# Causal attention with layer norm, then codebook-quantised gated feed-forward

A Trainium2 kernel in raw Bass, and a series of changes to it. Each change is traced through the code, then its result is given.

The attention phase runs 8 batches of 32 heads. In each step PE issues one head's scores, transposes an earlier head's probabilities and multiplies a still earlier head's by its values. Between these, PE runs tasks from `FILL` for the neighbouring batches in two alternating `ps_x` banks, and ACT and DVE empty those banks, those of qk and aT tasks into high and low halves for split-precision products. The feed-forward phase walks 7 pairs of hidden tiles in 4 chunks. While one pair is used, ACT and DVE rebuild the next pair's weights from codes, with seven lines evaluated on ACT and joined by minimum and maximum on DVE, into the other half of `wt_hi` and `wt_lo`. Within each phase, counting semaphores awaited by each engine in its own program order are the ordering between engines.

## The inputs

The reference program's inputs, by name, type and shape:

~~~text
L0_attn_x: float32 [8, 256, 512]
L0_attn_Wq: float32 [512, 512]
L0_attn_bq: float32 [512]
L0_attn_Wk: float32 [512, 512]
L0_attn_bk: float32 [512]
L0_attn_Wv: float32 [512, 512]
L0_attn_bv: float32 [512]
L0_attn_Wo: float32 [512, 512]
L0_attn_bo: float32 [512]
L0_ffn_gate_q: int32 [1792, 512]
L0_ffn_gate_absmax: float32 [14336]
L0_ffn_up_q: int32 [1792, 512]
L0_ffn_up_absmax: float32 [14336]
L0_ffn_down_q: int32 [512, 1792]
L0_ffn_down_absmax: float32 [14336]
~~~

## The kernel

This version passes the check below. Parts that the changes do not touch are left out, as marked.

~~~python
from contextlib import ExitStack
import numpy as np
import concourse.bass as bass
from concourse import mybir
ALU = mybir.AluOpType
ACT = mybir.ActivationFunctionType
AX_X = mybir.AxisListType.X
F32 = mybir.dt.float32
F32R = mybir.dt.float32r
F16 = mybir.dt.float16
BF16 = mybir.dt.bfloat16
P = 128
B, L, D, H = 8, 256, 512, 32
HD = D // H
M = 1792
KT = D // P
QT = L // P
TILES = B * QT
PAIRS = H // 2
GROUPS = H // 4
CAUSAL = P + L
VW = 3 * HD + 1
VS = VW + 1
PSCALE = 2048.0
BIG = 1.0e30
EPS = 1e-5
MT = M // P
MPAIRS = MT // 2
CHUNK = 4 * P
CHUNKS = TILES // 4
UNITS = 6
LEFT = [(0.30380722880363464, 1.1266505718231201), (0.1301555633544922, 0.12570475041866302),
        (0.09966795146465302, 0.01456246618181467)]
LEFT_LAST = 0.09105003625154495
RIGHT = [(0.08134990185499191, -0.0017695986898615956), (0.0918029397726059, -0.0292965117841959),
         (0.12190717458724976, -0.16882602870464325), (0.2770431637763977, -1.2163453102111816)]
LINES = LEFT + RIGHT
ZERO_CODE = 7.0
FILL = {s: [] for s in range(H)}
for n, task in enumerate([("qk", 0, 2), ("qk", 1, 2), ("qk", 2, 2), ("qk", 3, 2), ("o", 0, 0), ("o", 0, 1),
                          ("qk", 4, 2), ("qk", 5, 2), ("o", 1, 0), ("o", 1, 1), ("qk", 6, 2), ("qk", 7, 2),
                          ("v", 0, 0), ("v", 0, 1), ("v", 1, 0), ("v", 1, 1)]):
    FILL[min(2 * n + 1, 30)].append(task)
FILL[4] += [("aT", 0, 2), ("aT", 1, 2)]
for g in range(PAIRS):
    FILL[4 + 2 * g if g < PAIRS - 3 else 31].append(("stack", g, 2))
def tasks_of(first, last):
    steps, flat = {}, []
    for s in range(H):
        steps[s] = []
        for kind, n, half in FILL[s]:
            if (kind in ("aT", "o") and first) or (kind in ("qk", "stack", "v") and last):
                continue
            if half != 1:
                flat.append((kind, n))
            steps[s].append((kind, n, half, flat.index((kind, n))))
    return steps, flat
def attention_phase(nc, y, ident, x_t, x_tok, w_t, b_qk, b_v, b_o):
    with ExitStack() as ctx:
        def sb(name, shape, dt):
            return ctx.enter_context(nc.sbuf_tensor(name, shape, dt))
        def sem(name):
            return ctx.enter_context(nc.semaphore(name))
# ... lines 64 to 93 left out
        ps_s = [ctx.enter_context(nc.psum_tensor(f"ps_s{i}", [P, 512], F32)) for i in range(2)]
        ps_t = [ctx.enter_context(nc.psum_tensor(f"ps_t{i}", [P, 512], F32)) for i in range(2)]
        ps_o = [ctx.enter_context(nc.psum_tensor(f"ps_o{i}", [P, 512], F32)) for i in range(2)]
        ps_x = [ctx.enter_context(nc.psum_tensor(f"ps_x{i}", [P, 512], F32)) for i in range(2)]
# ... lines 98 to 111 left out
        scores_done, masked_done, probs_done = sem("scores_done"), sem("masked_done"), sem("probs_done")
        pt_done, pt_hi_done, pt_lo_done = sem("pt_done"), sem("pt_hi_done"), sem("pt_lo_done")
        pv_done, o_inv_done, o_sum_done, att_done = sem("pv_done"), sem("o_inv_done"), sem("o_sum_done"), sem("att_done")
        at_done, at_hi_done, at_lo_done = sem("at_done"), sem("at_hi_done"), sem("at_lo_done")
        o_done, bo_added, z_done = sem("o_done"), sem("bo_added"), sem("z_done")
        stats_done, moments_done, rs_done, x1_done = sem("stats_done"), sem("moments_done"), sem("rs_done"), sem("x1_done")
        pool_step = sem("pool_step")
        stage = y[:].rearrange("p (w k n) -> p w k n", w=4, k=KT)
        def w_scale(w):
            return -1.0 / 4.0 if w == 0 else 1.0
        def evacuated(kind, n, b):
            return {"qk": (qk_lo_done, 8 * (b + 1) + n + 1), "stack": (stack_copied, 16 * (b + 1) + n + 1),
                    "v": (v_summed, 2 * (b + 1) + n + 1), "aT": (at_lo_done, 2 * (b - 1) + n + 1),
                    "o": (z_done, 2 * (b - 1) + n + 1)}[kind]
        START = [("qk", n) for n in range(4)]
        for f in range(KT):
            START += [("stack", g) for g in range(4 * f, 4 * f + 4)]
            START += [("qk", n) for n in (2 * f + 4, 2 * f + 5) if n < 2 * KT]
        START += [("v", t) for t in range(QT)]
        block = ctx.enter_context(nc.Block())
        @block.sync
        def _(sp):
            sp.dma_start(x_in[:], x_t[0]).then_inc(x_loaded, 16)
            for w in range(4):
                sp.dma_start(stage[:, w], w_t[w]).then_inc(w_loaded[w], 16)
                if w == 0:
                    sp.dma_start(bqk[:], b_qk).then_inc(b_loaded, 16)
                    sp.dma_start(bv[:], b_v.to_broadcast([P, D])).then_inc(b_loaded, 16)
                    sp.dma_start(bo[:], b_o.to_broadcast([P, D])).then_inc(b_loaded, 16)
            sp.wait_ge(x_lo_done, 1)
            sp.dma_start(x_in[:], x_t[1]).then_inc(x_loaded, 16)
            sp.wait_ge(w_lo_done, 4)
            sp.dma_start(y[:].rearrange("p (t n) -> p t n", t=TILES), x_tok).then_inc(tok_loaded, 16)
            with sp.Fori(2, B) as b:
                sp.wait_ge(x_lo_done, b)
                sp.dma_start(x_in[:], x_t[bass.ds(b, 1)].rearrange("a p k n -> p (a k) n")).then_inc(x_loaded, 16)
# ... lines 148 to 196 left out
            def batch(b, par, first, last):
                for s in range(H):
                    if s == 0:
                        add_bo(b)
                    if s == 2 and not first:
                        normalise_heads(b - 1, GROUPS - 1)
                    if s >= 6 and s % 4 == 2:
                        normalise_heads(b, (s - 6) // 4)
                    if s == 13 and not first:
                        root(b - 1, 0)
                    if s == 21 and not first:
                        root(b - 1, 1)
                    if s in (27, 31) and not last:
                        v_rest_step(b + 1, 1 - par, (s - 27) // 4)
# ... lines 211 to 222 left out
        def _(act):
            def split_x(b):
                act.wait_ge(x_loaded, 16 * b + 16)
                if not (isinstance(b, int) and b == 0):
                    act.wait_ge(v_done, 2 * b)
                nc.scalar.activation(x_hi[:], x_in[:], ACT.Copy).then_inc(x_hi_done, 1)
            def evacuate(kind, n, bank, b, par):
                if kind == "qk":
                    f, w = n // 2, n % 2
                    act.wait_ge(qk_done, 8 * b + n + 1)
                    if not (isinstance(b, int) and b == 0 and f < 2):
                        act.wait_ge(stack_done, 16 * b + 4 * (f - 2) + 4)
                    nc.scalar.activation(qk_hi[:, f % 2, w], ps_x[bank][:, 0:L], ACT.Identity,
                                         bias=bqk[:, KT * w + f:KT * w + f + 1]).then_inc(qk_hi_done, 1)
                elif kind == "stack":
                    act.wait_ge(stack_done, 16 * b + n + 1)
                    nc.scalar.activation(stack[:, n], ps_x[bank][:], ACT.Copy).then_inc(stack_copied, 1)
                elif kind == "v":
                    act.wait_ge(v_summed, 2 * b + n + 1)
                    nc.scalar.activation(v_parts[:, par, n, :, 0:HD], v_sum[:].rearrange("p (h d) -> p h d", h=H),
                                         ACT.Copy).then_inc(v1_done, 1)
                elif kind == "aT":
                    act.wait_ge(at_done, 2 * b + n + 1)
                    nc.scalar.activation(at_hi[:, n], ps_x[bank][:], ACT.Copy).then_inc(at_hi_done, 1)
            def v2_step(b, par, t):
                act.wait_ge(v_rest_done, 2 * b + t + 1)
                nc.scalar.activation(v_parts[:, par, t, :, HD:2 * HD], v_rest[:].rearrange("p (h d) -> p h d", h=H),
                                     ACT.Copy).then_inc(v2_done, 1)
            def high_halves(head):
                act.wait_ge(pt_done, head + 1)
                if not (isinstance(head, int) and head < 2):
                    act.wait_ge(pv_done, head - 1)
                return nc.scalar.activation
            def batch(b, par, first, last):
                steps, flat = tasks_of(first, last)
                for s in range(H):
                    act.wait_ge(masked_done, 32 * b + s + 1)
                    if not (first and s < 2):
                        act.wait_ge(pt_done, 32 * b + s - 1)
                    for t, cols in ((0, slice(0, P)), (1, slice(P, CAUSAL))):
                        last_exp = nc.scalar.activation(probs[:, s % 2, cols], masked[:, s % 2, cols], ACT.Exp,
                                                        bias=low[:, s % 2, t:t + 1], scale=-1.0)
                    last_exp.then_inc(probs_done, 1)
                    if not (first and s == 0):
                        high_halves(32 * b + s - 1)(pt_hi[:, (s - 1) % 2], ps_t[(s - 1) % 2][:, 0:CAUSAL], ACT.Copy,
                                                    scale=PSCALE).then_inc(pt_hi_done, 1)
                    if s == 0 and not last:
                        split_x(b + 1)
                    for kind, n, half_, k in steps[s]:
                        if half_:
                            evacuate(kind, n, k % 2, b - 1 if kind in ("aT", "o") else b + 1,
                                     1 - par)
                    if s in (27, 31) and not last:
                        v2_step(b + 1, 1 - par, (s - 27) // 4)
            for w in range(4):
                act.wait_ge(w_loaded[w], 16)
                nc.scalar.activation(w_hi[:, w], stage[:, w], ACT.Copy, scale=w_scale(w)).then_inc(w_hi_done, 1)
                if w == 0:
                    split_x(0)
                    act.wait_ge(b_loaded, 48)
                    nc.scalar.activation(bqk[:, 0:KT], bqk[:, 0:KT], ACT.Copy, scale=w_scale(0)).then_inc(bq_done, 1)
            act.wait_ge(bq_done, 1)
            act.wait_ge(ones_done, 1)
            for k, (kind, n) in enumerate(START):
                evacuate(kind, n, k % 2, 0, 0)
                if kind == "v":
# ... lines 289 to 293 left out
            batch(B - 1, 1, False, True)
            high_halves(32 * B - 1)(pt_hi[:, 1], ps_t[1][:, 0:CAUSAL], ACT.Copy, scale=PSCALE).then_inc(pt_hi_done, 1)
            for t in range(QT):
                evacuate("aT", t, t, B - 1, 0)
        @block.vector
        def _(dve):
            heads = dve.alloc_register("heads")
            dve.reg_mov(heads, 0)
            def split_x(b):
                dve.wait_ge(x_hi_done, b + 1)
                nc.vector.tensor_tensor(x_lo[:], x_in[:], x_hi[:].bitcast(F32), ALU.subtract).then_inc(x_lo_done, 1)
            def evacuate(kind, n, bank, b):
                if kind == "qk":
                    f, w = n // 2, n % 2
                    dve.wait_ge(qk_hi_done, 8 * b + n + 1)
                    nc.vector.scalar_tensor_tensor(
                        qk_lo[:, f % 2, w], ps_x[bank][:, 0:L], bqk[:, KT * w + f:KT * w + f + 1],
                        qk_hi[:, f % 2, w].bitcast(F32), ALU.add, ALU.subtract).then_inc(qk_lo_done, 1)
                elif kind == "v":
                    dve.wait_ge(v_done, 2 * b + n + 1)
                    if not (isinstance(b, int) and b == 0 and n == 0):
                        dve.wait_ge(v_rest_done, 2 * b + n)
                    nc.vector.tensor_tensor(v_sum[:], ps_x[bank][:], bv[:], ALU.add).then_inc(v_summed, 1)
                elif kind == "aT":
                    dve.wait_ge(at_hi_done, 2 * b + n + 1)
                    nc.vector.tensor_tensor(at_lo[:, n], ps_x[bank][:], at_hi[:, n].bitcast(F32),
                                            ALU.subtract).then_inc(at_lo_done, 1)
                elif kind == "o":
                    dve.wait_ge(o_done, 2 * b + n + 1)
                    dve.wait_ge(bo_added, 2 * b + n + 1)
                    cols = y[:, bass.ds((2 * b + n) * D, D)]
                    nc.vector.tensor_tensor(cols, ps_x[bank][:], cols, ALU.add).then_inc(z_done, 1)
            def layernorm(b, t, stage_):
                cols = y[:, bass.ds((2 * b + t) * D, D)]
                if stage_ == 0:
                    dve.wait_ge(tok_loaded, 16)
                    dve.wait_ge(z_done, 2 * b + t + 1)
                    nc.vector.bn_stats(stats[:], cols).then_inc(stats_done, 1)
                elif stage_ == 1:
                    dve.wait_ge(tok_loaded, 16)
                    dve.wait_ge(stats_done, 2 * b + t + 1)
                    nc.vector.bn_aggr(moments[:], stats[:]).then_inc(moments_done, 1)
                else:
                    dve.wait_ge(rs_done, 2 * b + t + 1)
                    nc.vector.tensor_scalar(cols, cols, moments[:, 0:1], rs[:, 3:4], ALU.subtract,
                                            ALU.mult).then_inc(x1_done, 1)
            def sum_heads(b, g):
# ... lines 341 to 345 left out
                nc.vector.tensor_reduce(o_sum[:], out[:, :, 0:3 * HD].rearrange("p h (c d) -> p h d c", c=3),
                                        axis=AX_X, op=ALU.add).then_inc(o_sum_done, 1)
            def low_halves(head, ring):
                dve.wait_ge(pt_hi_done, head + 1)
                nc.vector.scalar_tensor_tensor(pt_lo[:, ring], ps_t[ring][:, 0:CAUSAL], PSCALE, pt_hi[:, ring],
                                               ALU.mult, ALU.subtract).then_inc(pt_lo_done, 1)
            def batch(b, par, first, last):
                steps, flat = tasks_of(first, last)
                for s in range(H):
                    dve.reg_add(heads, heads, 1)
                    dve.wait_ge(mask_done, 1)
                    dve.wait_ge(scores_done, heads)
                    for t, cols, part in ((0, slice(0, P), slice(P, L)), (1, slice(P, CAUSAL), slice(0, L))):
                        last_min = nc.vector.tensor_tensor_reduce(
                            out=masked[:, s % 2, cols], in0=ps_s[s % 2][:, cols], in1=mask[:, part], scale=1.0,
                            scalar=3.0e38, op0=ALU.add, op1=ALU.min, accum_out=low[:, s % 2, t:t + 1])
                    last_min.then_inc(masked_done, 1)
                    if not (first and s == 0):
                        low_halves(32 * b + s - 1, (s - 1) % 2)
                    if s == 0 and not last:
                        split_x(b + 1)
                    if s == 2 and not first:
                        sum_heads(b - 1, GROUPS - 1)
                    if s >= 6 and s % 4 == 2:
                        sum_heads(b, (s - 6) // 4)
                    for kind, n, half_, k in steps[s]:
                        if half_:
                            evacuate(kind, n, k % 2, b - 1 if kind in ("aT", "o") else b + 1)
                    if s in (12, 13, 15) and not first:
                        layernorm(b - 1, 0, {12: 0, 13: 1, 15: 2}[s])
                    if s in (20, 21, 23) and not first:
                        layernorm(b - 1, 1, {20: 0, 21: 1, 23: 2}[s])
            for w in range(4):
                dve.wait_ge(w_hi_done, w + 1)
                nc.vector.scalar_tensor_tensor(
                    w_lo[:, w].rearrange("p k n -> p (k n)"), stage[:, w].rearrange("p k n -> p (k n)"), w_scale(w),
                    w_hi[:, w].rearrange("p k n -> p (k n)").bitcast(F32), ALU.mult, ALU.subtract,
                ).then_inc(w_lo_done, 1)
                if w == 0:
                    split_x(0)
            dve.wait_ge(bq_done, 1)
            for k, (kind, n) in enumerate(START):
                evacuate(kind, n, k % 2, 0)
            batch(0, 0, True, False)
# ... lines 390 to 392 left out
            batch(B - 1, 1, False, True)
            low_halves(32 * B - 1, 1)
            sum_heads(B - 1, GROUPS - 1)
            for t in range(QT):
                evacuate("aT", t, t, B - 1)
            for t in range(QT):
# ... lines 399 to 402 left out
        def _(pe):
            def products(out, parts, first, last):
# ... lines 405 to 407 left out
                return done
            def task(kind, n, half_, bank, b, b_of):
                out = ps_x[bank]
                first, last = {0: (0, 6), 1: (6, 12), 2: (0, 12)}[half_]
                if kind == "qk":
                    f, w = n // 2, n % 2
                    pe.wait_ge(x_lo_done, b_of + 1)
                    cols = slice(f * P, (f + 1) * P)
                    products(out[:, 0:L], [(w_hi[:, w, k, cols], w_lo[:, w, k, cols], x_hi[:, k], x_lo[:, k])
                                           for k in range(KT)], first, last).then_inc(qk_done, 1)
                elif kind == "stack":
                    f, pair = n // 4, n % 4
                    pe.wait_ge(qk_lo_done, 8 * b_of + 2 * f + 2)
                    for w in range(2):
                        half_out = out[:, w * L:(w + 1) * L]
                        nc.tensor.matmul(half_out, sel[:, 2 * w, pair], qk_hi[:, f % 2, w], start=True, stop=False)
                        done = nc.tensor.matmul(half_out, sel[:, 2 * w + 1, pair], qk_lo[:, f % 2, w],
                                                start=False, stop=True)
                    done.then_inc(stack_done, 1)
                elif kind == "v":
                    rows = slice(n * P, (n + 1) * P)
                    done = products(out[:], [(x_hi[:, k, rows], x_lo[:, k, rows], w_hi[:, 2, k], w_lo[:, 2, k])
                                             for k in range(KT)], first, last)
                    if half_:
                        done.then_inc(v_done, 1)
                elif kind == "aT":
                    pe.wait_ge(att_done, 8 * b_of + 8)
                    for f in range(KT):
                        done = nc.tensor.transpose(out[:, f * P:(f + 1) * P], att[:, n, f * P:(f + 1) * P], ident[:])
                    done.then_inc(at_done, 1)
                elif kind == "o":
                    pe.wait_ge(at_lo_done, 2 * b_of + n + 1)
                    done = products(out[:], [(at_hi[:, n, f * P:(f + 1) * P], at_lo[:, n, f * P:(f + 1) * P],
                                              w_hi[:, 3, f], w_lo[:, 3, f]) for f in range(KT)], first, last)
                    if half_:
                        done.then_inc(o_done, 1)
            def transpose_probs(head, ring):
                pe.wait_ge(probs_done, head + 1)
                if not (isinstance(head, int) and head < 2):
                    pe.wait_ge(pt_lo_done, head - 1)
                for c in range(3):
                    done = nc.tensor.transpose(ps_t[ring][:, c * P:(c + 1) * P], probs[:, ring, c * P:(c + 1) * P],
                                               ident[:])
                done.then_inc(pt_done, 1)
            def values(b, par, h):
                ring, g, j = h % 2, h // 4, h % 4
                pe.wait_ge(pt_lo_done, 32 * b + h + 1)
                if h == 0:
                    pe.wait_ge(v3_done, 2 * b + 2)
                if j == 0 and not (isinstance(b, int) and b == 0 and g < 2):
                    pe.wait_ge(o_sum_done, 8 * b + g - 1)
                for t, blocks in ((0, ((0, 0),)), (1, ((1, 0), (2, 1)))):
                    out = ps_o[g % 2][:, (4 * t + j) * VS:(4 * t + j) * VS + VW]
                    todo = [(pt, c, k) for c, k in blocks for pt in (pt_hi, pt_lo)]
                    for n, (pt, c, k) in enumerate(todo):
                        done = nc.tensor.matmul(out, pt[:, ring, c * P:(c + 1) * P], v_parts[:, par, k, h],
                                                start=n == 0, stop=n == len(todo) - 1)
                done.then_inc(pv_done, 1)
            def fill(tasks, flat, b, first):
                for kind, n, half_, k in tasks:
                    if half_ != 1:
                        if k >= 2:
                            pe.wait_ge(*evacuated(*flat[k - 2], b))
                        else:
                            pe.wait_ge(*last_evacuated(b, k, first))
                    task(kind, n, half_, k % 2, b, b - 1 if kind in ("aT", "o") else b + 1)
            def batch(b, par, first, last):
                steps, flat = tasks_of(first, last)
                for s in range(H):
                    g, rows = s // 2, slice(64 * (s % 2), 64 * (s % 2) + 64)
                    if s % 2 == 0:
                        pe.wait_ge(stack_copied, 16 * b + g + 1)
                    if not (first and s < 2):
                        pe.wait_ge(masked_done, 32 * b + s - 1)
                    for t in range(QT):
                        done = nc.tensor.matmul(ps_s[s % 2][:, t * P:t * P + (t + 1) * P],
                                                stack[rows, g, t * P:(t + 1) * P],
                                                stack[rows, g, L:L + (t + 1) * P], start=True, stop=True)
                    done.then_inc(scores_done, 1)
                    fill(steps[s][:2], flat, b, first)
                    if not (first and s == 0):
                        transpose_probs(32 * b + s - 1, (s - 1) % 2)
                    if not (first and s < 2):
                        if s < 2:
                            values(b - 1, 1 - par, H - 2 + s)
                        else:
                            values(b, par, s - 2)
                    fill(steps[s][2:], flat, b, first)
            def last_evacuated(b, k, first):
                kind, n = (START if first else tasks_of(False, False)[1])[-2:][k]
                return evacuated(kind, n, b - 1)
            pe.wait_ge(sel_done, 32)
            pe.wait_ge(ident_done, 1)
            pe.wait_ge(w_lo_done, 2)
            for k, (kind, n) in enumerate(START):
                if kind == "v" and n == 0:
                    pe.wait_ge(w_lo_done, 4)
                if k >= 2:
                    pe.wait_ge(*evacuated(*START[k - 2], -1))
                task(kind, n, 2, k % 2, -1, 0)
            batch(0, 0, True, False)
            with pe.Fori(0, (B - 2) // 2) as i:
# ... lines 510 to 518 left out
            for t in range(QT):
                pe.wait_ge(at_lo_done, 2 * (B - 1) + t + 1)
                task("o", t, 2, t, B, B - 1)
def rstd_steps(nc, pool, moments, rs, consts, ready, count, steps, steps_before, done):
    pool.wait_ge(ready, count)
    nc.gpsimd.tensor_tensor(rs[:, 0:1], moments[:, 1:2], consts[:, 0:1], ALU.add).then_inc(steps, 1)
    pool.wait_ge(steps, steps_before + 1)
    nc.gpsimd.tensor_tensor(rs[:, 1:2], rs[:, 0:1], consts[:, 1:2], ALU.pow).then_inc(steps, 1)
    pool.wait_ge(steps, steps_before + 2)
    nc.gpsimd.tensor_tensor(rs[:, 2:3], rs[:, 1:2], rs[:, 1:2], ALU.mult).then_inc(steps, 1)
    pool.wait_ge(steps, steps_before + 3)
    nc.gpsimd.tensor_tensor(rs[:, 2:3], rs[:, 2:3], rs[:, 0:1], ALU.mult).then_inc(steps, 1)
    pool.wait_ge(steps, steps_before + 4)
    nc.gpsimd.tensor_tensor(rs[:, 2:3], rs[:, 2:3], consts[:, 1:2], ALU.mult).then_inc(steps, 1)
    pool.wait_ge(steps, steps_before + 5)
    nc.gpsimd.tensor_tensor(rs[:, 2:3], rs[:, 2:3], consts[:, 2:3], ALU.add).then_inc(steps, 1)
    pool.wait_ge(steps, steps_before + 6)
    nc.gpsimd.tensor_tensor(rs[:, 3:4], rs[:, 1:2], rs[:, 2:3], ALU.mult).then_inc(done, 1)
RSTD_STEPS = 6
def ffn_phase(nc, y, ident, gate_q, up_q, down_q, gate_a, up_a, down_a, out):
    with ExitStack() as ctx:
        def sb(name, shape, dt):
            return ctx.enter_context(nc.sbuf_tensor(name, shape, dt))
        def sem(name):
            return ctx.enter_context(nc.semaphore(name))
# ... lines 544 to 562 left out
        ps_g = [ctx.enter_context(nc.psum_tensor(f"ps_g{i}", [P, 512], F32)) for i in range(2)]
        ps_u = [ctx.enter_context(nc.psum_tensor(f"ps_u{i}", [P, 512], F32)) for i in range(2)]
        ps_y = [ctx.enter_context(nc.psum_tensor(f"ps_y{i}", [P, 512], F32)) for i in range(4)]
# ... lines 566 to 569 left out
        xt_done, xt_hi_done, xt_lo_done = sem("xt_done"), sem("xt_hi_done"), sem("xt_lo_done")
        gate_done, up_done, silu_done = sem("gate_done"), sem("up_done"), sem("silu_done")
        hid_done, h_hi_done, h_lo_done = sem("hid_done"), sem("h_hi_done"), sem("h_lo_done")
        down_done, added = sem("down_done"), sem("added")
        stats_done, moments_done, rs_done, pool_step, norm_done, stored = (
            sem("f_stats_done"), sem("f_moments_done"), sem("f_rs_done"), sem("f_pool_step"), sem("norm_done"),
            sem("stored"))
        DEQ = 8
        L1, R1, L2, R2, L3, R3, CODE, SCALED = range(DEQ)
        def unit(u):
            return u // 3, u % 3
        def weights_by(slot):
            return 54 * slot // 8
        def lines_by(slot):
            done = weights_by(slot)
            return done // 9 * 9 + (8 if done % 9 else 0)
        block = ctx.enter_context(nc.Block())
        @block.sync
        def _(sp):
            def load(pair, u, first):
                tile, matrix = unit(u)
                if not (first and u < 2):
                    sp.wait_ge(z_done, 6 * pair + u - 1)
                    sp.wait_ge(deq, DEQ * (6 * pair + u - 2) + SCALED + 1)
                q = (gate_q, up_q, down_q)[matrix]
                a = (gate_a, up_a, down_a)[matrix]
                j = 2 * pair + tile
                sp.dma_start(codes[:, u % 2], q[bass.ds(j, 1)].rearrange("a p n -> (a p) n")).then_inc(loaded[u % 2], 16)
                for side in range(2):
                    row = a[bass.ds(j, 1), side, :].to_broadcast([64, D])
                    sp.dma_start(scales[64 * side:64 * side + 64, u % 2], row).then_inc(loaded[u % 2], 16)
            for u in range(UNITS):
                load(0, u, True)
            with sp.Fori(1, MPAIRS) as pair:
                for u in range(UNITS):
                    load(pair, u, False)
            for t in range(TILES):
                sp.wait_ge(norm_done, t + 1)
                sp.dma_start(out[t], y[:, t * D:(t + 1) * D]).then_inc(stored, 16)
            sp.wait_ge(stored, 16 * TILES)
        @block.gpsimd
        def _(pool):
            for n, value in enumerate((EPS, -0.5, 1.5)):
                nc.gpsimd.memset(consts[:, n:n + 1], value).then_inc(consts_done, 1)
            pool.wait_ge(consts_done, 3)
            for t in range(TILES):
                if t:
                    pool.wait_ge(norm_done, t)
                rstd_steps(nc, pool, moments, rs, consts, moments_done, t + 1, pool_step, RSTD_STEPS * t, rs_done)
        @block.scalar
        def _(act):
            def dequant(pair, par, k, first):
                u, n = k // 9, k % 9
                tile, matrix = unit(u)
                count = 6 * pair + u
                if n == 0:
                    act.wait_ge(loaded[u % 2], 48 * (3 * pair + u // 2 + 1))
                    if not (first and u < 2):
                        act.wait_ge(deq, DEQ * (count - 2) + L3 + 1)
                    nc.scalar.activation(z[:, u % 2], codes[:, u % 2], ACT.Copy, bias=-ZERO_CODE).then_inc(z_done, 1)
                elif n < 8:
                    if n == 1:
                        act.wait_ge(z_done, count + 1)
                    if not (first and u == 0):
                        reader = (L1, L1, L2, R1, R1, R2, R3)[n - 1]
                        act.wait_ge(deq, DEQ * (count - 1) + reader + 1)
                    slope, at_zero = LINES[n - 1]
                    nc.scalar.activation(lines[:, n - 1], z[:, u % 2], ACT.Copy, scale=slope, bias=at_zero
                                         ).then_inc(line_done, 1)
                else:
                    act.wait_ge(deq, DEQ * count + SCALED + 1)
                    if not (isinstance(pair, int) and pair < 2):
                        if matrix < 2:
                            act.wait_ge(up_done, 8 * (pair - 1))
                        else:
                            act.wait_ge(down_done, 16 * (pair - 1))
                    nc.scalar.activation(wt_hi[:, par, tile, matrix], w[:, u % 2], ACT.Copy).then_inc(w_hi_done, 1)
            def hidden(step, par, tile, first):
                count = 2 * step + tile
                act.wait_ge(gate_done, count + 1)
                if not (first and step == 0):
                    act.wait_ge(hid_done, count - 1)
                nc.scalar.activation(silu_g[:, tile], ps_g[tile][:], ACT.Silu).then_inc(silu_done, 1)
            def high_half(step, par, tile, first):
                count = 2 * step + tile
                act.wait_ge(hid_done, count + 1)
                if not (first and step < 2):
                    act.wait_ge(down_done, 4 * (step - 1))
                nc.scalar.activation(h_hi[:, par, tile], hid[:, tile], ACT.Copy).then_inc(h_hi_done, 1)
            def pair_steps(pair, par, first, last):
                for c in range(CHUNKS):
                    step = 4 * pair + c
                    for tile in range(2):
                        if not last:
                            for k in range(lines_by(2 * c + tile), lines_by(2 * c + tile + 1)):
                                dequant(pair + 1, 1 - par, k, False)
                        hidden(step, c % 2, tile, first)
                        high_half(step, c % 2, tile, first)
            for k in range(54):
                dequant(0, 0, k, True)
            for n in range(KT * CHUNKS):
                act.wait_ge(xt_done, n + 1)
                nc.scalar.activation(xt_hi[:, n % KT, (n // KT) * CHUNK:(n // KT + 1) * CHUNK], ps_y[n % 4][:],
                                     ACT.Copy).then_inc(xt_hi_done, 1)
            pair_steps(0, 0, True, False)
            with act.Fori(0, (MPAIRS - 3) // 2) as i:
                pair_steps(2 * i + 1, 1, False, False)
                pair_steps(2 * i + 2, 0, False, False)
            pair_steps(MPAIRS - 2, 1, False, False)
            pair_steps(MPAIRS - 1, 0, False, True)
        @block.vector
        def _(dve):
            def dequant(pair, par, k, first):
                u, n = k // 9, k % 9
                tile, matrix = unit(u)
                count = 6 * pair + u
                before = DEQ * count
                ready = 7 * count
                if n == L1:
                    dve.wait_ge(line_done, ready + 2)
                    nc.vector.tensor_tensor(left[:], lines[:, 0], lines[:, 1], ALU.min).then_inc(deq, 1)
                elif n == R1:
                    dve.wait_ge(line_done, ready + 5)
                    nc.vector.scalar_tensor_tensor(right[:], lines[:, 3], 0.0, lines[:, 4], ALU.max,
                                                   ALU.max).then_inc(deq, 1)
                elif n == L2:
                    dve.wait_ge(deq, before + L1 + 1)
                    nc.vector.tensor_tensor(left[:], left[:], lines[:, 2], ALU.min).then_inc(deq, 1)
                elif n == R2:
                    dve.wait_ge(line_done, ready + 6)
                    dve.wait_ge(deq, before + R1 + 1)
                    nc.vector.tensor_tensor(right[:], right[:], lines[:, 5], ALU.max).then_inc(deq, 1)
                elif n == L3:
                    dve.wait_ge(deq, before + L2 + 1)
                    nc.vector.scalar_tensor_tensor(left[:], z[:, u % 2], LEFT_LAST, left[:], ALU.mult,
                                                   ALU.min).then_inc(deq, 1)
                elif n == R3:
                    dve.wait_ge(line_done, ready + 7)
                    dve.wait_ge(deq, before + R2 + 1)
                    nc.vector.tensor_tensor(right[:], right[:], lines[:, 6], ALU.max).then_inc(deq, 1)
                elif n == CODE:
                    dve.wait_ge(deq, before + R3 + 1)
                    if not (first and u < 2):
                        dve.wait_ge(w_lo_done, count - 1)
                    nc.vector.scalar_tensor_tensor(w[:, u % 2], left[:], 0.0, right[:], ALU.min,
                                                   ALU.add).then_inc(deq, 1)
                elif n == SCALED:
                    dve.wait_ge(deq, before + CODE + 1)
                    dve.wait_ge(loaded[u % 2], 48 * (3 * pair + u // 2 + 1))
                    nc.vector.tensor_tensor(w[:, u % 2], w[:, u % 2], scales[:, u % 2], ALU.mult).then_inc(deq, 1)
                else:
                    dve.wait_ge(w_hi_done, count + 1)
                    nc.vector.tensor_tensor(wt_lo[:, par, tile, matrix], w[:, u % 2],
                                            wt_hi[:, par, tile, matrix].bitcast(F32), ALU.subtract
                                            ).then_inc(w_lo_done, 1)
            def hidden(step, par, tile, first):
                count = 2 * step + tile
                dve.wait_ge(up_done, count + 1)
                dve.wait_ge(silu_done, count + 1)
                if not (first and step == 0):
                    dve.wait_ge(h_lo_done, count - 1)
                nc.vector.tensor_tensor(hid[:, tile], ps_u[tile][:], silu_g[:, tile], ALU.mult).then_inc(hid_done, 1)
            def low_half(step, par, tile):
                dve.wait_ge(h_hi_done, 2 * step + tile + 1)
                nc.vector.tensor_tensor(h_lo[:, par, tile], hid[:, tile], h_hi[:, par, tile].bitcast(F32),
                                        ALU.subtract).then_inc(h_lo_done, 1)
            def add(step, c):
                for r in range(4):
                    cols = y[:, (4 * c + r) * D:(4 * c + r + 1) * D]
                    dve.wait_ge(down_done, 4 * step + r + 1)
                    nc.vector.tensor_tensor(cols, ps_y[r][:], cols, ALU.add).then_inc(added, 1)
            def normalise(c):
                for t in range(4 * c, 4 * c + 4):
                    cols = y[:, t * D:(t + 1) * D]
                    dve.wait_ge(added, 4 * (4 * (MPAIRS - 1)) + t + 1)
                    nc.vector.bn_stats(stats[:, t % 2], cols).then_inc(stats_done, 1)
                    dve.wait_ge(stats_done, t + 1)
                    nc.vector.bn_aggr(moments[:], stats[:, t % 2]).then_inc(moments_done, 1)
                    dve.wait_ge(rs_done, t + 1)
                    nc.vector.tensor_scalar(cols, cols, moments[:, 0:1], rs[:, 3:4], ALU.subtract,
                                            ALU.mult).then_inc(norm_done, 1)
            def pair_steps(pair, par, first, last):
                for c in range(CHUNKS):
                    step = 4 * pair + c
                    if not (first and c < 2):
                        add(step - 2, (c - 2) % 4)
                    if last and c >= 2:
                        normalise(c - 2)
                    for tile in range(2):
                        if not last:
                            for k in range(weights_by(2 * c + tile), weights_by(2 * c + tile + 1)):
                                dequant(pair + 1, 1 - par, k, False)
                        hidden(step, c % 2, tile, first)
                        low_half(step, c % 2, tile)
            for k in range(54):
                dequant(0, 0, k, True)
            for n in range(KT * CHUNKS):
                dve.wait_ge(xt_hi_done, n + 1)
                cols = slice((n // KT) * CHUNK, (n // KT + 1) * CHUNK)
                nc.vector.tensor_tensor(xt_lo[:, n % KT, cols], ps_y[n % 4][:], xt_hi[:, n % KT, cols].bitcast(F32),
# ... lines 770 to 780 left out
        def _(pe):
            def gate_up(step, par, tile, c, first):
# ... lines 783 to 786 left out
                for matrix, bank, done_sem in ((0, ps_g[tile], gate_done), (1, ps_u[tile], up_done)):
                    n = 0
                    for k in range(KT):
                        hi = wt_hi[:, par, tile, matrix, k * P:(k + 1) * P]
                        lo = wt_lo[:, par, tile, matrix, k * P:(k + 1) * P]
                        for s, m in ((hi, xt_hi), (hi, xt_lo), (lo, xt_hi)):
                            done = nc.tensor.matmul(bank[:], s, m[:, k, cols], start=n == 0, stop=n == 3 * KT - 1)
                            n += 1
                    done.then_inc(done_sem, 1)
            def down(step, par, w_par, first):
                pe.wait_ge(h_lo_done, 2 * step + 2)
                for r in range(4):
# ... lines 799 to 804 left out
                    for tile in range(2):
                        w_hi, w_lo = wt_hi[:, w_par, tile, 2], wt_lo[:, w_par, tile, 2]
                        for s, m in ((h_hi, w_hi), (h_hi, w_lo), (h_lo, w_hi)):
                            done = nc.tensor.matmul(ps_y[r][:], s[:, par, tile, rows], m, start=n == 0, stop=n == 5)
                            n += 1
                    done.then_inc(down_done, 1)
            def pair_steps(pair, par, first, last):
                pe.wait_ge(w_lo_done, 6 * pair + 6)
                for c in range(CHUNKS):
                    step = 4 * pair + c
# ... lines 815 to 818 left out
            for n in range(KT * CHUNKS):
# ... lines 820 to 822 left out
                for r in range(4):
                    t = 4 * c + r
                    done = nc.tensor.transpose(ps_y[n % 4][:, r * P:(r + 1) * P],
                                               y[:, t * D + f * P:t * D + (f + 1) * P], ident[:])
                done.then_inc(xt_done, 1)
            pe.wait_ge(xt_lo_done, KT * CHUNKS)
            pair_steps(0, 0, True, False)
# ... lines 830 to 835 left out
def build(nc, x_t, x_tok, w_t, b_qk, b_v, b_o, gate_q, up_q, down_q, gate_a, up_a, down_a, out):
    with nc.sbuf_tensor("y", [P, TILES * D], F32) as y, nc.sbuf_tensor("ident", [P, P], F32) as ident:
        attention_phase(nc, y, ident, x_t, x_tok, w_t, b_qk, b_v, b_o)
        ffn_phase(nc, y, ident, gate_q, up_q, down_q, gate_a, up_a, down_a, out)
def kernel(L0_attn_x, L0_attn_Wq, L0_attn_bq, L0_attn_Wk, L0_attn_bk, L0_attn_Wv, L0_attn_bv, L0_attn_Wo, L0_attn_bo,
# ... lines 841 to 843 left out
    def features(w):
        return np.asarray(w).T.reshape(KT, P, D).transpose(1, 0, 2)
# ... lines 846 to 866 left out
    args = [nc.dram_tensor(name, a.shape, mybir.dt.from_np(a.dtype), kind="ExternalInput").ap()
            for name, a in arrays.items()]
    out = nc.dram_tensor("out", (TILES, P, D), F32, kind="ExternalOutput").ap()
# ... lines 870 to 873 left out
~~~

## The check

Each version is built for the chip and then run in the instruction-level simulator with its race detector on. The run must end, and the outputs must be finite and agree with the reference within bounds. A version can fail by a data race (a PSUM bank conflict among them), a semaphore race, a deadlock, NaN or inf, wrong values, a read of memory that it has not written, or a refusal by the build. The simulator fills memory that was never written with NaN and refuses most reads of bytes that still belong to an earlier tile.

## Change 1, to the kernel above

~~~diff
--- before.py
+++ after.py
@@ -40,10 +40,11 @@
 for n, task in enumerate([("qk", 0, 2), ("qk", 1, 2), ("qk", 2, 2), ("qk", 3, 2), ("o", 0, 0), ("o", 0, 1),
                           ("qk", 4, 2), ("qk", 5, 2), ("o", 1, 0), ("o", 1, 1), ("qk", 6, 2), ("qk", 7, 2),
                           ("v", 0, 0), ("v", 0, 1), ("v", 1, 0), ("v", 1, 1)]):
-    FILL[min(2 * n + 1, 30)].append(task)
+    FILL[2 * n + 1].append(task)
 FILL[4] += [("aT", 0, 2), ("aT", 1, 2)]
-for g in range(PAIRS):
-    FILL[4 + 2 * g if g < PAIRS - 3 else 31].append(("stack", g, 2))
+for g in range(PAIRS - 2):
+    FILL[4 + 2 * g].append(("stack", g, 2))
+FILL[31] += [("stack", PAIRS - 2, 2), ("stack", PAIRS - 1, 2)]
 def tasks_of(first, last):
     steps, flat = {}, []
     for s in range(H):
@@ -263,15 +264,15 @@
                         last_exp = nc.scalar.activation(probs[:, s % 2, cols], masked[:, s % 2, cols], ACT.Exp,
                                                         bias=low[:, s % 2, t:t + 1], scale=-1.0)
                     last_exp.then_inc(probs_done, 1)
-                    if not (first and s == 0):
-                        high_halves(32 * b + s - 1)(pt_hi[:, (s - 1) % 2], ps_t[(s - 1) % 2][:, 0:CAUSAL], ACT.Copy,
-                                                    scale=PSCALE).then_inc(pt_hi_done, 1)
                     if s == 0 and not last:
                         split_x(b + 1)
                     for kind, n, half_, k in steps[s]:
                         if half_:
                             evacuate(kind, n, k % 2, b - 1 if kind in ("aT", "o") else b + 1,
                                      1 - par)
+                    if not (first and s == 0):
+                        high_halves(32 * b + s - 1)(pt_hi[:, (s - 1) % 2], ps_t[(s - 1) % 2][:, 0:CAUSAL], ACT.Copy,
+                                                    scale=PSCALE).then_inc(pt_hi_done, 1)
                     if s in (27, 31) and not last:
                         v2_step(b + 1, 1 - par, (s - 27) // 4)
             for w in range(4):
@@ -360,8 +361,6 @@
                             out=masked[:, s % 2, cols], in0=ps_s[s % 2][:, cols], in1=mask[:, part], scale=1.0,
                             scalar=3.0e38, op0=ALU.add, op1=ALU.min, accum_out=low[:, s % 2, t:t + 1])
                     last_min.then_inc(masked_done, 1)
-                    if not (first and s == 0):
-                        low_halves(32 * b + s - 1, (s - 1) % 2)
                     if s == 0 and not last:
                         split_x(b + 1)
                     if s == 2 and not first:
@@ -375,6 +374,8 @@
                         layernorm(b - 1, 0, {12: 0, 13: 1, 15: 2}[s])
                     if s in (20, 21, 23) and not first:
                         layernorm(b - 1, 1, {20: 0, 21: 1, 23: 2}[s])
+                    if not (first and s == 0):
+                        low_halves(32 * b + s - 1, (s - 1) % 2)
             for w in range(4):
                 dve.wait_ge(w_hi_done, w + 1)
                 nc.vector.scalar_tensor_tensor(
@@ -463,14 +464,6 @@
                         done = nc.tensor.matmul(out, pt[:, ring, c * P:(c + 1) * P], v_parts[:, par, k, h],
                                                 start=n == 0, stop=n == len(todo) - 1)
                 done.then_inc(pv_done, 1)
-            def fill(tasks, flat, b, first):
-                for kind, n, half_, k in tasks:
-                    if half_ != 1:
-                        if k >= 2:
-                            pe.wait_ge(*evacuated(*flat[k - 2], b))
-                        else:
-                            pe.wait_ge(*last_evacuated(b, k, first))
-                    task(kind, n, half_, k % 2, b, b - 1 if kind in ("aT", "o") else b + 1)
             def batch(b, par, first, last):
                 steps, flat = tasks_of(first, last)
                 for s in range(H):
@@ -484,7 +477,13 @@
                                                 stack[rows, g, t * P:(t + 1) * P],
                                                 stack[rows, g, L:L + (t + 1) * P], start=True, stop=True)
                     done.then_inc(scores_done, 1)
-                    fill(steps[s][:2], flat, b, first)
+                    for kind, n, half_, k in steps[s]:
+                        if half_ != 1:
+                            if k >= 2:
+                                pe.wait_ge(*evacuated(*flat[k - 2], b))
+                            else:
+                                pe.wait_ge(*last_evacuated(b, k, first))
+                        task(kind, n, half_, k % 2, b, b - 1 if kind in ("aT", "o") else b + 1)
                     if not (first and s == 0):
                         transpose_probs(32 * b + s - 1, (s - 1) % 2)
                     if not (first and s < 2):
@@ -492,7 +491,6 @@
                             values(b - 1, 1 - par, H - 2 + s)
                         else:
                             values(b, par, s - 2)
-                    fill(steps[s][2:], flat, b, first)
             def last_evacuated(b, k, first):
                 kind, n = (START if first else tasks_of(False, False)[1])[-2:][k]
                 return evacuated(kind, n, b - 1)
@@ -638,11 +636,6 @@
                                          ).then_inc(line_done, 1)
                 else:
                     act.wait_ge(deq, DEQ * count + SCALED + 1)
-                    if not (isinstance(pair, int) and pair < 2):
-                        if matrix < 2:
-                            act.wait_ge(up_done, 8 * (pair - 1))
-                        else:
-                            act.wait_ge(down_done, 16 * (pair - 1))
                     nc.scalar.activation(wt_hi[:, par, tile, matrix], w[:, u % 2], ACT.Copy).then_inc(w_hi_done, 1)
             def hidden(step, par, tile, first):
                 count = 2 * step + tile
~~~

The change respreads FILL, places all fill tasks of a step before transpose_probs, moves high_halves and low_halves behind the evacuations, and drops the up_done and down_done waits before the wt_hi write. Two things are to be checked: whether PE has finished reading a wt_hi half before ACT rewrites it, and whether every evacuation PE awaits in a step can run before that step's pt_done.

In `pair_steps(pair, ...)` ACT calls `dequant(pair + 1, 1 - par, k, False)`; that half was last read by the matmuls of `pair - 1`, and for pair 0 by none. `lines_by` gives 0, 8, 17, 26, 27, 35, 44, 53, 54. The first `wt_hi` write, k = 8, falls in slot 1, behind tile 0's `high_half`, which waited for `hid_done` 8 * pair + 1. DVE raises that only after `up_done` 8 * pair + 1. Matmuls complete in program order (the Trainium skill, "TensorE: Matmul & The Clock Gate"), so all gate and up reads of `pair - 1` are over. The first `matrix` 2 write, k = 26, is in slot 3, behind `high_half` of step 4 * pair + 1, which waited for `down_done` 16 * pair. That counts every down of `pair - 1`.

PE awaits an evacuation of its own step in steps 4 and 31: stack 0 awaits `at_lo_done` of aT 0, and stack 14 awaits `v_summed` of v 1. ACT and DVE evacuate before that step's `high_halves` and `low_halves`. ACT's earlier wait, `pt_done` 32 * b + s - 1, was met in PE's step s - 1. PE therefore reaches `transpose_probs`.

Verdict: it passes the check.

Result: the version passed the check.

## Change 2, on top of change 1

~~~diff
--- before.py
+++ after.py
@@ -576,11 +576,6 @@
         L1, R1, L2, R2, L3, R3, CODE, SCALED = range(DEQ)
         def unit(u):
             return u // 3, u % 3
-        def weights_by(slot):
-            return 54 * slot // 8
-        def lines_by(slot):
-            done = weights_by(slot)
-            return done // 9 * 9 + (8 if done % 9 else 0)
         block = ctx.enter_context(nc.Block())
         @block.sync
         def _(sp):
@@ -636,6 +631,11 @@
                                          ).then_inc(line_done, 1)
                 else:
                     act.wait_ge(deq, DEQ * count + SCALED + 1)
+                    if not (isinstance(pair, int) and pair < 2):
+                        if matrix < 2:
+                            act.wait_ge(up_done, 8 * (pair - 1))
+                        else:
+                            act.wait_ge(down_done, 16 * (pair - 1))
                     nc.scalar.activation(wt_hi[:, par, tile, matrix], w[:, u % 2], ACT.Copy).then_inc(w_hi_done, 1)
             def hidden(step, par, tile, first):
                 count = 2 * step + tile
@@ -654,7 +654,7 @@
                     step = 4 * pair + c
                     for tile in range(2):
                         if not last:
-                            for k in range(lines_by(2 * c + tile), lines_by(2 * c + tile + 1)):
+                            for k in range(54 * (2 * c + tile) // 8, 54 * (2 * c + tile + 1) // 8):
                                 dequant(pair + 1, 1 - par, k, False)
                         hidden(step, c % 2, tile, first)
                         high_half(step, c % 2, tile, first)
@@ -750,7 +750,8 @@
                         normalise(c - 2)
                     for tile in range(2):
                         if not last:
-                            for k in range(weights_by(2 * c + tile), weights_by(2 * c + tile + 1)):
+                            a, z_ = 54 * (2 * c + tile) // 8, 54 * (2 * c + tile + 1) // 8
+                            for k in range(a, z_):
                                 dequant(pair + 1, 1 - par, k, False)
                         hidden(step, c % 2, tile, first)
                         low_half(step, c % 2, tile)
~~~

The change restores the up_done and down_done waits before the wt_hi write, and replaces weights_by and lines_by with one split of the 54 dequant steps for both engines. Two things are to be checked: whether every line_done count DVE awaits in a slot is reached before ACT waits on hid_done, and whether the restored up_done and down_done counts are reached without the wt_hi write they precede.

The prelude's 54 `dequant` steps leave `line_done` at 6 * 7 = 42. In slot 0 of pair 0 both engines run k = 0 to 5 of pair 1, where `count` is 6 and `ready` is 42. ACT's k = 0 writes `z` and k = 1 to 5 write five lines, so `line_done` reaches 47. DVE's order is `L1`, `R1`, `L2`, `R2`: `L1` needs 44 and `R1` needs 47, but `R2` at k = 3 needs `ready + 6` = 48.

ACT's sixth line is k = 6, in slot 1. Before it stands `high_half(0, ...)` for tile 0 with `act.wait_ge(hid_done, count + 1)`, that is 1. DVE raises `hid_done` in `hidden`, after its slot 0 loop, and it stands in that loop at `R2`. ACT waits for DVE, DVE waits for ACT, and `hid_done` stays 0 for every engine that needs its first count.

The restored waits play no part here: the `pair` passed is the integer 1, so they are skipped. For a later pair p they count matmuls of pairs 0 to p - 2, whose weights were written earlier. The run deadlocks in the first slot.

Verdict: it deadlocks.

Result: the version deadlocked.

~~~text
DeadlockException: Deadlock detected!
simulate(): machine quiescent with 51 timeline(s) still parked — deadlock:
  core 0 I-10534: parked on DeviceAcquire { device: Engine { engine: PE, component: WAIT_STAGE }, role: OTHER, parts: DeviceParts { mask: 65535, mode: 0 } }
  core 0 I-10534: parked on SemWait { wait: SyncWait { sync_type: semaphore, id: 166, ant_name: Some("hid_done"), wait_mode: sem_ge_imm, wait_value: Some(1), wait_reg: None }, receive_overhead_ns: 29 }
  core 0 I-10535: parked on DeviceAcquire { device: Engine { engine: PE, component: WAIT_STAGE }, role: OTHER, parts: DeviceParts { mask: 65535, mode: 0 } }
  core 0 I-10536: parked on DeviceAcquire { device: Engine { engine: PE, component: WAIT_STAGE }, role: OTHER, parts: DeviceParts { mask: 65535, mode: 0 } }
[cut]
~~~

## Change 3, on top of change 1

This one passes the check and is taken as given; a later change starts from it.

~~~diff
--- before.py
+++ after.py
@@ -464,6 +464,14 @@
                         done = nc.tensor.matmul(out, pt[:, ring, c * P:(c + 1) * P], v_parts[:, par, k, h],
                                                 start=n == 0, stop=n == len(todo) - 1)
                 done.then_inc(pv_done, 1)
+            def fill(tasks, flat, b, first):
+                for kind, n, half_, k in tasks:
+                    if half_ != 1:
+                        if k >= 2:
+                            pe.wait_ge(*evacuated(*flat[k - 2], b))
+                        else:
+                            pe.wait_ge(*last_evacuated(b, k, first))
+                    task(kind, n, half_, k % 2, b, b - 1 if kind in ("aT", "o") else b + 1)
             def batch(b, par, first, last):
                 steps, flat = tasks_of(first, last)
                 for s in range(H):
@@ -636,6 +644,11 @@
                                          ).then_inc(line_done, 1)
                 else:
                     act.wait_ge(deq, DEQ * count + SCALED + 1)
+                    if not (isinstance(pair, int) and pair < 2):
+                        if matrix < 2:
+                            act.wait_ge(up_done, 8 * (pair - 1))
+                        else:
+                            act.wait_ge(down_done, 16 * (pair - 1))
                     nc.scalar.activation(wt_hi[:, par, tile, matrix], w[:, u % 2], ACT.Copy).then_inc(w_hi_done, 1)
             def hidden(step, par, tile, first):
                 count = 2 * step + tile
~~~

## Change 4, on top of change 3

~~~diff
--- before.py
+++ after.py
@@ -40,11 +40,10 @@
 for n, task in enumerate([("qk", 0, 2), ("qk", 1, 2), ("qk", 2, 2), ("qk", 3, 2), ("o", 0, 0), ("o", 0, 1),
                           ("qk", 4, 2), ("qk", 5, 2), ("o", 1, 0), ("o", 1, 1), ("qk", 6, 2), ("qk", 7, 2),
                           ("v", 0, 0), ("v", 0, 1), ("v", 1, 0), ("v", 1, 1)]):
-    FILL[2 * n + 1].append(task)
+    FILL[min(2 * n + 1, 30)].append(task)
 FILL[4] += [("aT", 0, 2), ("aT", 1, 2)]
-for g in range(PAIRS - 2):
-    FILL[4 + 2 * g].append(("stack", g, 2))
-FILL[31] += [("stack", PAIRS - 2, 2), ("stack", PAIRS - 1, 2)]
+for g in range(PAIRS):
+    FILL[4 + 2 * g if g < PAIRS - 3 else 31].append(("stack", g, 2))
 def tasks_of(first, last):
     steps, flat = {}, []
     for s in range(H):
@@ -264,15 +263,15 @@
                         last_exp = nc.scalar.activation(probs[:, s % 2, cols], masked[:, s % 2, cols], ACT.Exp,
                                                         bias=low[:, s % 2, t:t + 1], scale=-1.0)
                     last_exp.then_inc(probs_done, 1)
+                    if not (first and s == 0):
+                        high_halves(32 * b + s - 1)(pt_hi[:, (s - 1) % 2], ps_t[(s - 1) % 2][:, 0:CAUSAL], ACT.Copy,
+                                                    scale=PSCALE).then_inc(pt_hi_done, 1)
                     if s == 0 and not last:
                         split_x(b + 1)
                     for kind, n, half_, k in steps[s]:
                         if half_:
                             evacuate(kind, n, k % 2, b - 1 if kind in ("aT", "o") else b + 1,
                                      1 - par)
-                    if not (first and s == 0):
-                        high_halves(32 * b + s - 1)(pt_hi[:, (s - 1) % 2], ps_t[(s - 1) % 2][:, 0:CAUSAL], ACT.Copy,
-                                                    scale=PSCALE).then_inc(pt_hi_done, 1)
                     if s in (27, 31) and not last:
                         v2_step(b + 1, 1 - par, (s - 27) // 4)
             for w in range(4):
@@ -361,6 +360,8 @@
                             out=masked[:, s % 2, cols], in0=ps_s[s % 2][:, cols], in1=mask[:, part], scale=1.0,
                             scalar=3.0e38, op0=ALU.add, op1=ALU.min, accum_out=low[:, s % 2, t:t + 1])
                     last_min.then_inc(masked_done, 1)
+                    if not (first and s == 0):
+                        low_halves(32 * b + s - 1, (s - 1) % 2)
                     if s == 0 and not last:
                         split_x(b + 1)
                     if s == 2 and not first:
@@ -374,8 +375,6 @@
                         layernorm(b - 1, 0, {12: 0, 13: 1, 15: 2}[s])
                     if s in (20, 21, 23) and not first:
                         layernorm(b - 1, 1, {20: 0, 21: 1, 23: 2}[s])
-                    if not (first and s == 0):
-                        low_halves(32 * b + s - 1, (s - 1) % 2)
             for w in range(4):
                 dve.wait_ge(w_hi_done, w + 1)
                 nc.vector.scalar_tensor_tensor(
~~~

The change caps FILL at step 30, puts the last three stack tasks at step 31, and moves high_halves and low_halves ahead of the evacuations, leaving the PE order as it is. Two things are to be checked: whether scores have finished reading each stack entry before ACT rewrites it, and whether evacuations PE awaits within a step can run before that step's transpose_probs raises pt_done.

Scores of step s read `stack[rows, g, ...]` with g = s // 2, so entry g is last read in step 2 * g + 1. Stack task g runs in step 4 + 2 * g for g below 13 and in step 31 for 13 to 15, always behind those scores on PE. ACT rewrites the entry after `stack_done`, and matmuls complete in program order (the Trainium skill, "TensorE: Matmul & The Clock Gate"). The entries are safe.

In `batch(0, 0, True, False)` step 31 holds stack 13, 14 and 15, at k = 23, 24 and 25. Before stack 15 PE awaits stack 13's evacuation: `stack_copied` 16 + 13 + 1 = 30, standing at 29. ACT evacuates stack 13 in step 31, but `high_halves(30)` now comes first and awaits `pt_done` 31. That count comes from `transpose_probs(30)`, which PE issues after its task loop, so `pt_done` stays 30. PE waits for ACT and ACT for PE; DVE's `low_halves` stands behind `pt_hi_done`.

Step 4 of a later batch has the same fault, stack 0 awaiting aT 0. Batch 0 drops `aT`, so step 31 is met first.

Verdict: it deadlocks.

Result: the version deadlocked.

~~~text
DeadlockException: Deadlock detected!
simulate(): machine quiescent with 7 timeline(s) still parked — deadlock:
  Core 0: ACT waits for PE, PE waits for ACT.
  The program has branches, so an instruction said to be still to come may never run.
  Core 0: ACT is stuck at I-924 (EventSemaphore, just before kernel.py:267): pt_done (Sem134) is 30 and must be >= 31. PE I-4479 (Matmult, kernel.py:449) would add 1, but comes 8 instructions after I-4470, where PE is stuck; 97 more instructions would add to it.
  Core 0: PE is stuck at I-4470 (EventSemaphore, just before kernel.py:423): stack_copied (Sem124) is 29 and must be >= 30. ACT I-927 (Activation, kernel.py:239) would add 1, but comes 2 instructions after I-924, where ACT is stuck; 34 more instructions would add to it.
[cut]
~~~

## Change 5, on top of change 1

~~~diff
--- before.py
+++ after.py
@@ -124,11 +124,7 @@
             return {"qk": (qk_lo_done, 8 * (b + 1) + n + 1), "stack": (stack_copied, 16 * (b + 1) + n + 1),
                     "v": (v_summed, 2 * (b + 1) + n + 1), "aT": (at_lo_done, 2 * (b - 1) + n + 1),
                     "o": (z_done, 2 * (b - 1) + n + 1)}[kind]
-        START = [("qk", n) for n in range(4)]
-        for f in range(KT):
-            START += [("stack", g) for g in range(4 * f, 4 * f + 4)]
-            START += [("qk", n) for n in (2 * f + 4, 2 * f + 5) if n < 2 * KT]
-        START += [("v", t) for t in range(QT)]
+        START = [("qk", n) for n in range(8)] + [("stack", g) for g in range(PAIRS)] + [("v", t) for t in range(QT)]
         block = ctx.enter_context(nc.Block())
         @block.sync
         def _(sp):
@@ -636,6 +632,11 @@
                                          ).then_inc(line_done, 1)
                 else:
                     act.wait_ge(deq, DEQ * count + SCALED + 1)
+                    if not (isinstance(pair, int) and pair < 2):
+                        if matrix < 2:
+                            act.wait_ge(up_done, 8 * (pair - 1))
+                        else:
+                            act.wait_ge(down_done, 16 * (pair - 1))
                     nc.scalar.activation(wt_hi[:, par, tile, matrix], w[:, u % 2], ACT.Copy).then_inc(w_hi_done, 1)
             def hidden(step, par, tile, first):
                 count = 2 * step + tile
~~~

The change reorders START so that all eight qk tasks precede every stack task, and puts up_done or down_done waits before the wt_hi write. Two things are to be checked: whether the stack_done count that ACT awaits before reusing a qk_hi slot is reachable in the START order, and whether the up_done and down_done counts cover the last reads of the wt_hi half being rewritten.

`qk_hi` has two slots, indexed `f % 2` with f = n // 2, so qk 4 with f = 2 reuses the slot of f = 0. For it ACT executes `act.wait_ge(stack_done, 16 * b + 4 * (f - 2) + 4)`, which is 4 at b = 0. In the new `START` the first stack task stands at k = 8, behind qk 0 to 7. Before each task with k >= 2 PE awaits the evacuation of task k - 2. qk 4 and qk 5 need `qk_lo_done` 3 and 4, which arrive; qk 6 needs 5.

The fifth `qk_lo_done` is DVE's evacuation of qk 4, which awaits `qk_hi_done` 5. ACT raises that by evacuating qk 4, and it stands at `stack_done` 4 with the count at 0. PE waits for DVE, DVE for ACT, and ACT for PE's stack tasks, which stand behind qk 6.

The other place holds. Pair p rewrites the half last read by p - 2; 8 * (p - 1) and 16 * (p - 1) count every up and down group of pairs 0 to p - 2, and gate matmuls precede their up group on PE. The feed-forward phase is never reached: the start-up tasks deadlock.

Verdict: it deadlocks.

Result: the version deadlocked.

~~~text
DeadlockException: Deadlock detected!
simulate(): machine quiescent with 13 timeline(s) still parked — deadlock:
  Core 0: DVE waits for ACT, ACT waits for PE, PE waits for DVE.
  The program has branches, so an instruction said to be still to come may never run.
  Core 0: DVE is stuck at I-2069 (TensorScalarPtr, kernel.py:306): qk_hi_done (Sem121) is 4 and must be >= 5. ACT I-600 (Activation, kernel.py:232) would add 1, but ACT is stuck at it; 27 more instructions would add to it.
  Core 0: ACT is stuck at I-600 (Activation, kernel.py:232): stack_done (Sem123) is 0 and must be >= 4. PE I-3655 (Matmult, kernel.py:421) would add 1, but comes 30 instructions after I-3623, where PE is stuck; 63 more
~~~
